# A change to a kernel

A Trainium2 kernel in raw Bass. Each change is traced through the code before it is run; then its result is given, and at the end why.

## The inputs

From the reference program:

~~~python
kernel_name = 'mk_audio_tower_d1_tok_audfeat256_r4_e2315c'
~~~

The reference program's inputs, by name, type and shape:

~~~text
x: float32 [32, 375, 64]
L0_tok_score_proj: float32 [64, 1]
L0_attn_qkv_w: float32 [192, 64]
L0_attn_qkv_b: float32 [192]
L0_attn_proj_w: float32 [64, 64]
L0_attn_proj_b: float32 [64]
L0_attn_logit_scale: float32 [8]
L0_attn_mlp1_w: float32 [96, 2]
L0_attn_mlp1_b: float32 [96]
L0_attn_mlp2_w: float32 [8, 96]
L0_attn_mlp2_b: float32 [8]
L0_ffn_gamma: float32 [64]
L0_ffn_beta: float32 [64]
L0_ffn_Wr: float32 [64, 8]
L0_ffn_br: float32 [8]
L0_ffn_W1: float32 [8, 64, 128]
L0_ffn_b1: float32 [8, 128]
L0_ffn_W2: float32 [8, 128, 64]
L0_ffn_b2: float32 [8, 64]
~~~

## The kernel

This version passes the check below. Parts that the changes do not touch are left out, as marked.

~~~python
import concourse.bass as bass
from concourse import mybir
from contextlib import ExitStack
B, N, C = 32, 375, 64
NSEL = N // 2
H, D = 8, 8
E, HID = 8, 128
META = 96
HALF = (NSEL + 1) // 2
LQ = 2 * HALF
REST = NSEL - HALF
TP, TC = 125, 3
REL = LQ + NSEL - 1
KSCALE = 16.0
WSCALE = 64.0
QW = 32
NCH, CB = 8, 4
CT = 2 * CB
EPS = 1e-5
MAGIC = float(0x5F3759DF)
class Batch:
    def __init__(self, pair, rest):
        self.pair, self.rest = pair, rest
    def __add__(self, d):
        return Batch(self.pair, self.rest + d)
    @property
    def n(self):
        return 2 * self.pair + self.rest
    @property
    def buf(self):
        return self.rest % 2
    @property
    def turn(self):
        return self.pair + self.rest // 2
    def within(self, count):
        return not isinstance(self.pair, int) or 0 <= self.n < count
def passed(eng, sem, value):
    if not isinstance(value, int) or value > 0:
        eng.wait_ge(sem, value)
def held(eng, sem, value, spare):
    passed(eng, sem, value)
    eng.sem_inc(spare, 1)
def audio_tower(nc, x, score_proj, qkv_w, qkv_b, proj_w, proj_b, logit_scale, mlp1_w, mlp1_b,
                mlp2_w, mlp2_b, gamma, beta, Wr, br, W1, b1, W2, b2, rel_log, out):
    f32, f16, i32 = mybir.dt.float32, mybir.dt.float16, mybir.dt.int32
    ALU, ACT, AX = mybir.AluOpType, mybir.ActivationFunctionType, mybir.AxisListType
    bias_dram = nc.dram_tensor("bias_scratch", (3, H, HALF, REL), f16, kind="Internal").ap()
    ctx = ExitStack()
    with ctx:
        def sb(name, shape, dt=f32):
            return ctx.enter_context(nc.sbuf_tensor(name, shape, dt))
        def ps(name, banks):
            return ctx.enter_context(nc.psum_tensor(name, [128, 512 * banks], f32))
        def sem(name):
            return ctx.enter_context(nc.semaphore(name))
        ident = sb("ident", [128, 128])
        ident16 = sb("ident16", [128, 128], f16)
        before = sb("before", [TP, TC, N])
# ... lines 59 to 61 left out
        wscore = sb("wscore", [TP, C])
        w_qkv = sb("w_qkv", [C + 1, 3 * C])
# ... lines 64 to 82 left out
        X = sb("X", [TP, 2, TC, C + 1])
        prod = sb("prod", [TP, TC, C])
# ... lines 85 to 91 left out
        mv = sb("mv", [HALF, 2, 2, 2])
        xn = sb("xn", [HALF, 2, C])
        xnT = sb("xnT", [C + 1, LQ])
        qkv = sb("qkv", [HALF, 2, 2, 3 * C])
        sq = sb("sq", [HALF, 2, 2 * C])
        nv = sb("nv", [HALF, 4 * H + 2])
        ni = sb("ni", [HALF, 4 * H + 2], i32)
        ny = sb("ny", [HALF, 4 * H + 2])
# ... lines 100 to 106 left out
        V = sb("V", [128, 2, 2, H, QW])
        P = sb("P", [128, 4, 4, LQ])
# ... lines 109 to 156 left out
        MA = ps("MA", 1)
        MB = ps("MB", 1)
        MA16 = MA[:, :].bitcast(f16)
        MC = s2[:, 1024:1536]
# ... lines 161 to 170 left out
        S = {n: sem(n) for n in names}
        (c_wscore, c_qkvw, c_qkvb, c_projw, c_projb, c_ls, c_rel, c_mlp, c_moe, c_moeb, const_pool, const_dve, const_act,
         const_pe, bias_stored, bias_loaded, score, ranks_row, rank_done, onehot_done, gathered,
         sel_out, gate_steps, xn_done, xnT_ready, xnT_out, qkv_ready, qkv_out,
         norm_steps, newton_done, stack_dve, stack_hi, max_clear, t1_ready, t1_out, v_done,
         s1_ready, neg_max, t2_ready, t2_out, s2_ready, exp_done, pv_done, oT_out, to_ready,
         on_done, onT_ready, onT_out, pr_ready, h_done, n_stat, n_pool, n_hi, xsT_ready, xsT_out,
         lg_ready, gates, th_done, h_ready, gelu_done, y_ready, y_dve, out_done0,
         out_done1) = [S[n] for n in names]
        x_loaded = [sem("x_loaded0"), sem("x_loaded1")]
        spare = sem("spare")
        out_done = [out_done0, out_done1]
        x_v = x.rearrange("b (p c) f -> b p c f", c=TC)
        FIRST, LAST = 2, B - 6
        def steps(eng, step):
            for t in range(-6, FIRST):
                step(Batch(0, t))
            with eng.Fori(FIRST // 2, LAST // 2) as k:
                step(Batch(k, 0))
                step(Batch(k, 1))
            for t in range(LAST, B + 1):
                step(Batch(0, t))
        def chunk_steps(eng, step):
            for c in range(-2, 2):
                step(Batch(0, c))
            with eng.Fori(1, (NCH - 2) // 2) as k:
                step(Batch(k, 0))
                step(Batch(k, 1))
            for c in range(NCH - 2, NCH):
                step(Batch(0, c))
        block = ctx.enter_context(nc.Block())
        @block.sync
        def _(sp):
            def load_x(b):
                passed(sp, gathered, b.n - 1)
                sp.dma_start(X[:, b.buf, :, 0:C], x_v[b.n, :, :, :]).then_inc(x_loaded[b.buf], 16)
            sp.dma_start(wscore[:, :], score_proj.rearrange("f o -> o f").broadcast_to([TP, C])).then_inc(c_wscore, 16)
            load_x(Batch(0, 0))
            load_x(Batch(0, 1))
# ... lines 210 to 222 left out
            def store(c):
                if not c.within(NCH):
                    return
                sp.wait_ge(y_dve, 24 * (c.n + 1))
                for half, rows in ((0, HALF), (1, REST)):
                    dst = out[bass.ds(c.n * CB, CB), half * HALF:half * HALF + rows, :].rearrange("b p f -> p b f")
                    src = yo[0:rows, c.buf, :, :].rearrange("p (b t) f -> p b t f", t=2)[:, :, half, :]
                    sp.dma_start(dst, src).then_inc(out_done[c.buf], 16)
# ... lines 231 to 234 left out
        def _(pool):
            nc.gpsimd.memset(ident[:, :], 0.0).then_inc(const_pool, 1)
            nc.gpsimd.memset(tiny[:, :], -1e-37).then_inc(const_pool, 1)
            nc.gpsimd.iota(place_i[:, :], pattern=[[1, LQ]], base=0, channel_multiplier=0).then_inc(const_pool, 1)
            nc.gpsimd.iota(prio_i[:, :], pattern=[[-1, E]], base=E, channel_multiplier=0).then_inc(const_pool, 1)
            pool.wait_ge(const_pool, 4)
            nc.gpsimd.affine_select(out=ident[:, :], in_=ident[:, :], compare_op=ALU.not_equal, fill=1.0,
                                    base=0, pattern=[[-1, 128]], channel_multiplier=1).then_inc(const_pool, 1)
            for c in range(TC):
                nc.gpsimd.affine_select(out=before[:, c, :], in_=tiny[:, :], compare_op=ALU.is_gt, fill=0.0,
                                        base=c, pattern=[[-1, TC], [-3, TP]],
                                        channel_multiplier=TC).then_inc(const_pool, 1)
            def newton(sems, count, base, y, v, t):
                for r in range(3):
                    nc.gpsimd.tensor_tensor(t, y, y, ALU.mult).then_inc(sems, 1)
                    pool.wait_ge(sems, base + 4 * r + 1)
                    nc.gpsimd.tensor_tensor(t, t, v, ALU.mult).then_inc(sems, 1)
                    held(pool, sems, base + 4 * r + 2, spare)
                    nc.gpsimd.tensor_scalar(t, t, -0.5, 1.5, ALU.mult, ALU.add).then_inc(sems, 1)
                    pool.wait_ge(sems, base + 4 * r + 3)
                    nc.gpsimd.tensor_tensor(y, y, t, ALU.mult).then_inc(sems, 1)
                    if r < 2 or count > 12:
                        pool.wait_ge(sems, base + 4 * r + 4)
            def step(t):
                b = t + 1
                if b.within(B):
                    pool.wait_ge(qkv_out, 2 * (b.n + 1))
                    held(pool, pv_done, 4 * (b.n - 1), spare)
                    for tile in range(2):
                        nc.gpsimd.tensor_copy(V[0:HALF, b.buf, tile, :, 0:D],
                                              qkv[:, b.buf, tile, 2 * C:3 * C].rearrange("p (h d) -> p h d", d=D)
                                              ).then_inc(v_done, 1)
                b = t + 2
                if b.within(B):
                    held(pool, t2_ready, b.n - 1, spare)
                    nc.gpsimd.memset(stack[:, b.buf, :, 0, :, 24:25].rearrange("p t h o -> p t (h o)"),
                                     0.0).then_inc(max_clear, 1)
                b = t + 5
                if b.within(B):
                    pool.wait_ge(rank_done, TC * (b.n + 1))
                    held(pool, gathered, b.n - 1, spare)
                    for c in range(TC):
                        nc.gpsimd.tensor_scalar(onehot[:, b.buf, c, :], place[:, :], rank[:, b.buf, c:c + 1],
                                                None, ALU.is_equal).then_inc(onehot_done, 1)
                turn = t + 4
                if turn.within(B + 1):
                    pool.wait_ge(norm_steps, 5 * (turn.n + 1))
                    newton(newton_done, 13, 13 * turn.n, ny[:, :], nv[:, :], nt[:, :])
                    passed(pool, stack_dve, 3 * turn.n - 5)
                    nc.gpsimd.tensor_tensor(qk_factor[:, :], ny[:, 0:4 * H],
                                            qk_scale[:, :, :, :].rearrange("p t q h -> p (t q h)"),
                                            ALU.mult).then_inc(newton_done, 1)
# ... lines 287 to 289 left out
            def bc(v):
                return v.rearrange("p (t o) -> p t o", o=1).broadcast_to([HALF, CT, C])
            def rows(v):
                return v.rearrange("p (o f) -> p o f", o=1).broadcast_to([HALF, CT, C])
# ... lines 294 to 322 left out
        def _(act):
            for half in range(2):
                act.dma_start(w_raw[:, half, :], qkv_w[half * META:(half + 1) * META, :]).then_inc(c_qkvw, 16)
            act.dma_start(w_qkv[C:C + 1, :], qkv_b.rearrange("(o n) -> o n", o=1)).then_inc(c_qkvb, 16)
            act.dma_start(wp_raw[:, :], proj_w).then_inc(c_projw, 16)
            act.dma_start(w_proj[C:C + 1, :], proj_b.rearrange("(o n) -> o n", o=1)).then_inc(c_projb, 16)
            act.dma_start(ls[:, :], logit_scale.rearrange("(o n) -> o n", o=1).broadcast_to([HALF, H])).then_inc(c_ls, 16)
            act.dma_start(rel[:, :], rel_log).then_inc(c_rel, 16)
            act.dma_start(m1t[:, :], mlp1_w.rearrange("m c -> c m"), allow_slow_non_contiguous=True).then_inc(c_mlp, 16)
            act.dma_start(m1b[:, :], mlp1_b.rearrange("(m o) -> m o", o=1)).then_inc(c_mlp, 16)
            act.dma_start(m2t[:, :], mlp2_w.rearrange("h m -> m h"), allow_slow_non_contiguous=True).then_inc(c_mlp, 16)
            act.dma_start(m2b[:, :], mlp2_b.rearrange("(o n) -> o n", o=1).broadcast_to([128, H])).then_inc(c_mlp, 16)
            act.wait_ge(c_mlp, 64)
            for r in range(2):
# ... lines 337 to 339 left out
            act.wait_ge(const_pe, 5)
            nc.scalar.activation(w_qkv[0:C, 0:META], MA[0:C, 0:META], ACT.Copy).then_inc(const_act, 1)
            nc.scalar.activation(w_qkv[0:C, META:2 * META], MA[0:C, META:2 * META], ACT.Copy).then_inc(const_act, 1)
            nc.scalar.activation(w_proj[0:C, :], MA[0:C, 192:192 + C], ACT.Copy).then_inc(const_act, 1)
            act.wait_ge(const_dve, 1)
            for half in range(2):
# ... lines 346 to 358 left out
            act.dma_start(b2raw[:, :], b2.rearrange("(o e) d -> o (e d)", o=1)).then_inc(c_moe, 16)
            act.dma_start(br_b[:, :], br.rearrange("(o n) -> o n", o=1).broadcast_to([HALF, E])).then_inc(c_moe, 16)
            act.dma_start(gam[:, :], gamma.rearrange("(o n) -> o n", o=1).broadcast_to([HALF, C])).then_inc(c_moe, 16)
            act.dma_start(bet[:, :], beta.rearrange("(o n) -> o n", o=1).broadcast_to([HALF, C])).then_inc(c_moe, 16)
            act.wait_ge(const_dve, 5)
            act.dma_start(bias_dram.rearrange("r h p w -> p (r h) w"),
                          dist16.rearrange("p r h w -> p (r h) w")).then_inc(bias_stored, 16)
            def exps(b, pair):
                if not b.within(B):
                    return
                rows = HALF - pair % 2
                passed(act, pv_done, 4 * (b.n - 1) + pair + 1)
                for k in range(2):
                    act.wait_ge(s2_ready, 8 * b.n + 2 * pair + k + 1)
                    nc.scalar.activation(P[0:rows, pair, 2 * k:2 * k + 2, :].rearrange("p j l -> p (j l)"),
                                         s2[0:rows, 512 * k:512 * k + 2 * LQ], ACT.Exp,
                                         scale=1.0 / KSCALE).then_inc(exp_done, 1)
            def step(t):
                b = t + (-1)
                if b.within(B):
                    act.wait_ge(pv_done, 4 * (b.n + 1))
                    passed(act, to_ready, b.n)
                    nc.scalar.activation(oT[:, :, :], MB[:, 0:2 * LQ].rearrange("p (g l) -> p g l", g=2),
                                         ACT.Copy).then_inc(oT_out, 1)
                b = t
                if b.within(B):
                    act.wait_ge(t2_ready, b.n + 1)
                    passed(act, s2_ready, 8 * b.n)
                    nc.scalar.activation(qT2[:, :, :], t2_view,
                                         ACT.Copy).then_inc(t2_out, 1)
                b = t + 4
                if b.within(B):
                    act.wait_ge(gathered, b.n + 1)
                    passed(act, gate_steps, 7 * b.n)
                    nc.scalar.activation(sel[:, :, :], MA[0:HALF, 0:2 * (C + 1)].rearrange("p (t f) -> p t f", t=2),
                                         ACT.Copy).then_inc(sel_out, 1)
                    act.wait_ge(sel_out, 2 * b.n + 1)
                    nc.scalar.activation(egate[:, :], sel[:, :, C], ACT.Exp, scale=-1.0).then_inc(sel_out, 1)
                exps(t, 0)
                b = t + (-1)
                if b.within(B):
                    act.wait_ge(onT_ready, b.n + 1)
                    passed(act, pr_ready, b.n)
                    nc.scalar.activation(onT[0:C, :], MB[0:C, 0:LQ], ACT.Copy).then_inc(onT_out, 1)
                exps(t, 1)
                b = t + 3
                if b.within(B):
                    act.wait_ge(xnT_ready, b.n + 1)
                    passed(act, qkv_ready, b.n)
                    nc.scalar.activation(xnT[0:C, :], MC[0:C, 0:LQ], ACT.Copy).then_inc(xnT_out, 1)
                exps(t, 2)
                b = t + 2
                if b.within(B):
                    act.wait_ge(stack_dve, 3 * b.n + 1)
                    passed(act, t2_ready, b.n - 1)
                    nc.scalar.activation(stack[:, b.buf, :, :, :, 0:D].rearrange("p t q h d -> p (t q h) d"),
                                         qn[:, :, :].rearrange("p t (g d) -> p (t g) d", d=D),
                                         ACT.Copy).then_inc(stack_hi, 1)
                    for qk, at in ((0, D), (1, 2 * D)):
                        nc.scalar.activation(stack[:, b.buf, :, qk, :, at:at + D],
                                             qn[:, :, qk * C:(qk + 1) * C].rearrange("p t (h d) -> p t h d", d=D),
                                             ACT.Copy).then_inc(stack_hi, 1)
                b = t + 3
                if b.within(B):
                    act.wait_ge(qkv_ready, b.n + 1)
                    passed(act, v_done, 2 * (b.n - 1))
                    passed(act, stack_dve, 3 * (b.n - 2) + 1)
                    pv = MC[0:HALF, 0:6 * C].rearrange("p (t f) -> p t f", t=2)
                    nc.scalar.activation(qkv[:, b.buf, :, :], pv, ACT.Copy).then_inc(qkv_out, 1)
                    passed(act, norm_steps, 5 * b.n + 1)
                    nc.scalar.activation(sq[:, :, :], pv[:, :, 0:2 * C], ACT.Square).then_inc(qkv_out, 1)
                exps(t, 3)
                b = t + 2
                if b.within(B):
                    act.wait_ge(t1_ready, b.n + 1)
                    passed(act, s1_ready, 8 * (b.n - 1))
                    nc.scalar.activation(qT1[:, b.buf, :, :], t1_view[:, 0, :, :],
                                         ACT.Copy).then_inc(t1_out, 1)
                    passed(act, s2_ready, 8 * (b.n - 1))
                    for hh in range(4):
                        q = slice(32 * hh, 32 * hh + 32)
                        nc.scalar.activation(kT[q, b.buf, :, hh, :],
                                             t1_view[q, 1, :, :],
                                             ACT.Copy).then_inc(t1_out, 1)
            steps(act, step)
            act.wait_ge(const_pe, 22)
            nc.scalar.activation(b1c[:, :], MB[:, 0:E], ACT.Copy).then_inc(const_act, 1)
            act.wait_ge(const_act, CONST_ACT + 1)
            def chunk(c):
                b = c + 2
                layer = c + 1
                for e in range(E):
# ... lines 451 to 457 left out
                    if e == 5 and b.within(NCH):
                        act.wait_ge(n_pool, 31 * b.n + 30)
                        passed(act, xsT_ready, b.n)
                        nc.scalar.activation(xs[:, :, 0:C], n_x[:, :, :], ACT.Copy).then_inc(n_hi, 1)
                if b.within(NCH):
                    act.wait_ge(xsT_ready, b.n + 1)
                    passed(act, h_ready, E * (b.n - 1))
                    passed(act, lg_ready, b.n - 1)
                    nc.scalar.activation(xsT[:, b.buf, :], MA16[:, 0:CT * HALF], ACT.Copy).then_inc(xsT_out, 1)
                    act.wait_ge(gates, 16 * b.n + 13)
                    nc.scalar.activation(th[:, :], dif[:, :], ACT.Tanh, scale=0.5).then_inc(th_done, 1)
            chunk_steps(act, chunk)
        @block.vector
        def _(dve):
            nc.vector.memset(bias_q[64:128, :, :, :], 0.0)
            nc.vector.memset(bias_k[64:128, :, :, :, :], 0.0)
            dve.wait_ge(c_ls, 16)
            nc.vector.tensor_scalar(ls[:, :], ls[:, :], LOG100, None, ALU.min).then_inc(const_dve, 1)
            dve.wait_ge(c_mlp, 64)
            nc.vector.tensor_scalar(m2bs[:, :], m2b[:, :], KSCALE, None, ALU.mult)
            nc.vector.tensor_copy(m2rep[:, :, :], m2t[:, :].rearrange("p (h o) -> p h o", o=1)
                                  .broadcast_to([META, H, 128])).then_inc(const_dve, 1)
            dve.wait_ge(const_act, 7 + 2 * H)
            nc.vector.tensor_copy(dist16[:, 0, :, :], dist[:, 0, :, :]).then_inc(const_dve, 1)
# ... lines 482 to 501 left out
            nc.vector.memset(V[0:HALF, :, :, :, D:D + 1].rearrange("p b t h o -> p (b t) (h o)"), 1.0).then_inc(const_dve, 1)
            def split_max(b, n):
                if not b.within(B):
                    return
                half, j = n // 4, n % 4
                dve.wait_ge(s1_ready, 8 * b.n + n + 1)
                nc.vector.tensor_reduce(stack[:, b.buf, half, 0, 2 * j:2 * j + 2, 24:25],
                                        s1[0:HALF, 512 * (n % 2):512 * (n % 2) + 2 * NSEL].rearrange("p (h m) -> p h m", h=2),
                                        AX.X, ALU.max, negate=True).then_inc(neg_max, 1)
            def step(t):
                squares = sq[:, :, :].rearrange("p t (g d) -> p (t g) d", d=D)
                scored, gated, turn, normed, last = t + 5, t + 4, t + 3, t + 2, t + (-1)
                if last.within(B):
                    dve.wait_ge(to_ready, last.n + 1)
                    to = MB[0:HALF, :].rearrange("p (g w) -> p g w", w=QW)
                    nc.vector.reciprocal(rz[:, :].rearrange("p (g o) -> p g o", o=1), to[:, :, D:D + 1]).then_inc(on_done, 1)
                    dve.wait_ge(on_done, 2 * last.n + 1)
                    nc.vector.tensor_tensor(on[:, :, :].rearrange("p t (g d) -> p (t g) d", d=D), to[:, :, 0:D],
                                            rz[:, :].rearrange("p (g o) -> p g o", o=1).broadcast_to([HALF, 16, D]),
                                            ALU.mult).then_inc(on_done, 1)
                if turn.within(B):
                    b = turn
                    dve.wait_ge(newton_done, 13 * b.n + 12)
                    passed(dve, xnT_ready, b.n)
                    for half in range(2):
                        nc.vector.tensor_scalar(xn[:, half, :], hsel[:, bass.ds(b.n, 1), half, :].rearrange("p o f -> p (o f)"),
                                                mv[:, b.buf, half, 0:1], ny[:, 4 * H + half:4 * H + half + 1], ALU.subtract,
                                                ALU.mult).then_inc(xn_done, 1)
                if normed.within(B):
                    b = normed
                    dve.wait_ge(newton_done, 13 * (b.n + 2))
                    passed(dve, stack_hi, 3 * b.n)
                    nc.vector.tensor_tensor(qn[:, :, :].rearrange("p t (g d) -> p t g d", d=D),
                                            qkv[:, b.buf, :, 0:2 * C].rearrange("p t (g d) -> p t g d", d=D),
                                            qk_factor[:, :].rearrange("p (t g o) -> p t g o", t=2, o=1).broadcast_to([HALF, 2, 2 * H, D]),
                                            ALU.mult).then_inc(stack_dve, 1)
                if gated.within(B):
                    b, k = gated, 7 * gated.n
                    dve.wait_ge(sel_out, 2 * (b.n + 1))
                    nc.vector.tensor_scalar(egate[:, :], egate[:, :], 1.0, None, ALU.add).then_inc(gate_steps, 1)
                    dve.wait_ge(gate_steps, k + 1)
                    nc.vector.reciprocal(gate[:, :], egate[:, :]).then_inc(gate_steps, 1)
                    dve.wait_ge(gate_steps, k + 2)
                    hb = hsel[:, bass.ds(b.n, 1), :, :].rearrange("p o t f -> p (o t) f")
                    nc.vector.tensor_tensor(hb, sel[:, :, 0:C],
                                            gate[:, :].rearrange("p (t o) -> p t o", o=1).broadcast_to([HALF, 2, C]),
                                            ALU.mult).then_inc(gate_steps, 1)
                if scored.within(B):
                    b = scored
                    dve.wait_ge(ranks_row, b.n + 1)
                    passed(dve, onehot_done, TC * (b.n - 1))
                    passed(dve, rank_done, TC * b.n)
                    for c in range(TC):
                        nc.vector.scalar_tensor_tensor(flags[:, c, :], MA[0:TP, 0:N], X[:, b.buf, c, C:C + 1],
                                                       before[:, c, :], ALU.subtract, ALU.is_gt,
                                                       accum_out=rank[:, b.buf, c:c + 1]).then_inc(rank_done, 1)
                if gated.within(B):
                    b, k = gated, 7 * gated.n
                    held(dve, gate_steps, k + 3, spare)
                    for half in range(2):
                        nc.vector.bn_stats(stats[:, half, :], hsel[:, bass.ds(b.n, 1), half, :].rearrange("p o f -> p (o f)")
                                           ).then_inc(gate_steps, 1)
                if gated.within(B):
                    held(dve, gate_steps, k + 5, spare)
                    for half in range(2):
                        nc.vector.bn_aggr(mv[:, gated.buf, half, :], stats[:, half, :]).then_inc(gate_steps, 1)
                if last.within(B):
                    dve.wait_ge(pr_ready, last.n + 1)
                    hb = hsel[:, bass.ds(last.n, 1), :, :].rearrange("p o t f -> p (o t f)")
                    nc.vector.tensor_tensor(hb, hb, MB[0:HALF, 0:2 * C], ALU.add).then_inc(h_done, 1)
                split_max(t + 1, 0)
                if (t + 6).within(B):
                    b = t + 6
                    dve.wait_ge(x_loaded[b.buf], 16 * (b.turn + 1))
                    nc.vector.tensor_tensor(prod[:, :, :], X[:, b.buf, :, 0:C],
                                            wscore[:, :].rearrange("p (o f) -> p o f", o=1).broadcast_to([TP, TC, C]),
                                            ALU.mult).then_inc(score, 1)
                split_max(t + 1, 1)
                if normed.within(B):
                    b = normed
                    dve.wait_ge(stack_hi, 3 * b.n + 1)
                    for qk, at in ((0, 2 * D), (1, D)):
                        nc.vector.tensor_tensor(stack[:, b.buf, :, qk, :, at:at + D],
                                                qn[:, :, qk * C:(qk + 1) * C].rearrange("p t (h d) -> p t h d", d=D),
                                                stack[:, b.buf, :, qk, :, 0:D], ALU.subtract).then_inc(stack_dve, 1)
                if (t + 6).within(B):
                    b = t + 6
                    dve.wait_ge(score, 2 * b.n + 1)
                    passed(dve, gathered, b.n - 1)
                    nc.vector.tensor_reduce(X[:, b.buf, :, C:C + 1], prod[:, :, :], AX.X, ALU.add).then_inc(score, 1)
                split_max(t + 1, 2)
                split_max(t + 1, 3)
                if (t + 4).within(B + 1):
                    b = t + 4
                    k = 5 * b.n
                    passed(dve, qkv_out, 2 * b.n)
                    passed(dve, newton_done, 13 * b.n)
                    nc.vector.tensor_reduce(nv[:, 0:4 * H].rearrange("p (g o) -> p g o", o=1), squares, AX.X,
                                            ALU.add).then_inc(norm_steps, 1)
                    passed(dve, gate_steps, 7 * (b.n + 1) if b.within(B) else 7 * B)
                    nc.vector.tensor_scalar(nv[:, 4 * H:4 * H + 2], mv[:, b.buf, :, 1], EPS, None,
                                            ALU.add).then_inc(norm_steps, 1)
                    dve.wait_ge(norm_steps, k + 1)
                    nc.vector.tensor_scalar(nv[:, 0:4 * H], nv[:, 0:4 * H], 1e-24, None, ALU.max).then_inc(norm_steps, 1)
                    dve.wait_ge(norm_steps, k + 3)
                    nc.vector.tensor_scalar(ni[:, :], nv[:, :].bitcast(i32), 1, None,
                                            ALU.logical_shift_right).then_inc(norm_steps, 1)
                    dve.wait_ge(norm_steps, k + 4)
                    nc.vector.tensor_scalar(ny[:, :].bitcast(i32), ni[:, :], -1.0, MAGIC, ALU.mult,
                                            ALU.add).then_inc(norm_steps, 1)
                split_max(t + 1, 4)
                split_max(t + 1, 5)
                split_max(t + 1, 6)
                split_max(t + 1, 7)
            dve.wait_ge(c_wscore, 16)
            steps(dve, step)
            dve.wait_ge(c_moe, 160)
            nc.vector.tensor_scalar(w1raw[:, :, :], w1raw[:, :, :], WSCALE, None, ALU.mult)
            nc.vector.tensor_scalar(wr_raw[:, :], wr_raw[:, :], WSCALE, None, ALU.mult).then_inc(const_dve, 1)
            dve.wait_ge(const_dve, CONST_DVE + 1)
            nc.vector.tensor_copy(w1s[:, :, 0, :], w1raw[:, :, :])
            nc.vector.tensor_copy(wrs[:, 0, :], wr_raw[:, :])
# ... lines 624 to 629 left out
            def guess(b, again):
# ... lines 631 to 638 left out
                dve.wait_ge(n_stat, k + 16)
                nc.vector.tensor_scalar(n_v[:, :], n_mv[:, :, 1], EPS, None, ALU.add).then_inc(n_stat, 1)
                dve.wait_ge(n_stat, k + 17)
                nc.vector.tensor_scalar(n_i[:, :], n_v[:, :].bitcast(i32), 1, None,
                                        ALU.logical_shift_right).then_inc(n_stat, 1)
                dve.wait_ge(n_stat, k + 18)
                nc.vector.tensor_scalar(n_y[:, :].bitcast(i32), n_i[:, :], -1.0, MAGIC, ALU.mult,
                                        ALU.add).then_inc(n_stat, 1)
            def combine(c, j):
                if not c.within(NCH):
# ... lines 649 to 653 left out
                nc.vector.tensor_tensor(yw[:, j % 2, :, :],
                                        s1[0:HALF, 512 * (j % 2):512 * (j % 2) + 512].rearrange("p (e d) -> p e d", e=E),
                                        wfull[:, c.buf, j, :].rearrange("p (e o) -> p e o", o=1).broadcast_to([HALF, E, C]),
                                        ALU.mult).then_inc(y_dve, 1)
                dve.wait_ge(y_dve, k + 1)
                nc.vector.tensor_reduce(yr[:, j % 2, :].rearrange("p (d o) -> p d o", o=1),
                                        yw[:, j % 2, :, :].rearrange("p e d -> p d e"), AX.X, ALU.add).then_inc(y_dve, 1)
                dve.wait_ge(y_dve, k + 2)
                hb = hsel[:, bass.ds(c.n * CB + j // 2, 1), j % 2, :].rearrange("p o f -> p (o f)")
                nc.vector.tensor_tensor(yo[:, c.buf, j, :], yr[:, j % 2, :], hb, ALU.add).then_inc(y_dve, 1)
            def b8(v):
                return v.rearrange("p (t o) -> p t o", o=1).broadcast_to([HALF, CT, E])
            def over_e(v):
                return v.rearrange("p (o e) -> p o e", o=1).broadcast_to([HALF, CT, E])
            def chunk(c):
# ... lines 669 to 681 left out
                if b.within(NCH):
                    k = 16 * b.n
                    dve.wait_ge(lg_ready, b.n + 1)
                    nc.vector.scalar_tensor_tensor(lg[:, :, :], MA[0:HALF, 0:CT * E].rearrange("p (t e) -> p t e", e=E),
                                                   1.0 / WSCALE, over_e(br_b[:, :]), ALU.mult, ALU.add).then_inc(gates, 1)
                    for r, (src, top, oh) in enumerate(((lg, top1, oh1), (lg2, top2, oh2))):
                        k += 6 * r
                        dve.wait_ge(gates, k + 1)
                        nc.vector.tensor_reduce(top[:, :].rearrange("p (t o) -> p t o", o=1), src[:, :, :], AX.X,
                                                ALU.max).then_inc(gates, 1)
                        dve.wait_ge(gates, k + 2)
                        nc.vector.tensor_tensor(eq[:, :, :], src[:, :, :], b8(top[:, :]), ALU.is_equal).then_inc(gates, 1)
# ... lines 694 to 716 left out
        def _(pe):
# ... lines 718 to 731 left out
            for n in range(2 * H):
# ... lines 733 to 735 left out
                mm(s2[:, 512 * (n % 4):512 * (n % 4) + REL], m2rep[:, h, :], hid[:, r * REL:(r + 1) * REL], start=True,
                   stop=True).then_inc(const_pe, 1)
            def row_max(b, n):
                if not b.within(B):
                    return
                half, j = n // 4, n % 4
                g, hh = j // 2, 2 * (j % 2)
                if n < 2:
                    pe.wait_ge(t1_out, 5 * b.n + 3 + 2 * n)
                passed(pe, neg_max, 8 * b.n + n - 1)
                o = s1[0:HALF, 512 * (n % 2):512 * (n % 2) + 2 * NSEL]
                mm(o, ident16[:, 0:HALF], bias_q[:, half, 2 * j:2 * j + 2, :].rearrange("p h m -> p (h m)"),
                   start=True, stop=False)
                mm(o.rearrange("p (h m) -> p h m", h=2), qT1[:, b.buf, g, half * HALF:(half + 1) * HALF],
                   kT[:, b.buf, g, hh:hh + 2, 0:NSEL], start=False, stop=True).then_inc(s1_ready, 1)
            def logits(b, u):
                if not b.within(B):
                    return
                g, tile, k = u // 4, u // 2 % 2, u % 2
                rows = HALF - tile
                if u == 0:
                    pe.wait_ge(t2_out, b.n + 1)
                passed(pe, exp_done, 8 * b.n + u - 1)
                at, h0 = 512 * k, 4 * g + 2 * k
                for part in range(2):
                    mm(s2[0:rows, at:at + 2 * LQ], ident16[:, 0:rows],
                       bias_k[:, tile, part, h0:h0 + 2, :].rearrange("p h l -> p (h l)"),
                       start=part == 0, stop=part == 1)
                for j in range(2):
                    last = mm(s2[0:rows, at + j * LQ:at + (j + 1) * LQ],
                              kT[:, b.buf, g, 2 * k + j, tile * HALF:tile * HALF + rows], qT2[:, g, :],
                              start=False, stop=True, skip_group_check=True)
                last.then_inc(s2_ready, 1)
            def weigh(b, u):
# ... lines 770 to 773 left out
                if u == 0:
                    pe.wait_ge(v_done, 2 * (b.n + 1))
                    passed(pe, h_done, b.n)
                for hh in range(4):
# ... lines 778 to 781 left out
            def step(t):
                b = t + 4
                if b.within(B):
                    pe.wait_ge(onehot_done, TC * (b.n + 1))
                    for half in range(2):
                        for c in range(TC):
                            last = mm(MA[0:HALF, half * (C + 1):(half + 1) * (C + 1)],
                                      onehot[:, b.buf, c, half * HALF:(half + 1) * HALF], X[:, b.buf, c, :],
                                      start=c == 0, stop=c == TC - 1)
                    last.then_inc(gathered, 1)
                b = t
                if b.within(B):
                    pe.wait_ge(neg_max, 8 * (b.n + 1))
                    pe.wait_ge(t1_out, 5 * min(b.n + 2, B) if isinstance(b.pair, int) else 5 * (b.n + 2))
                    for g in range(2):
                        for half in range(2):
                            last = nc.tensor.transpose(t2_view[:, g, half * HALF:(half + 1) * HALF],
                                                       stack[:, b.buf, half, 0, 4 * g:4 * g + 4, :].rearrange("p h w -> p (h w)"),
                                                       ident16[0:HALF, 0:HALF])
                    last.then_inc(t2_ready, 1)
                b = t + (-1)
                if b.within(B):
                    pe.wait_ge(oT_out, b.n + 1)
                    for half in range(2):
                        for g in range(2):
                            last = nc.tensor.transpose(MB[0:HALF, (2 * half + g) * 128:(2 * half + g + 1) * 128],
                                                       oT[:, g, half * HALF:(half + 1) * HALF], ident[:, :])
                    last.then_inc(to_ready, 1)
                logits(t, 0)
                logits(t, 1)
                b = t + (-1)
                if b.within(B):
                    held(pe, on_done, 2 * (b.n + 1), spare)
                    for half in range(2):
                        last = nc.tensor.transpose(MB[0:C, half * HALF:(half + 1) * HALF], on[:, half, :],
                                                   ident[0:HALF, 0:HALF])
                    last.then_inc(onT_ready, 1)
                logits(t, 2)
                b = t + 5
                if b.within(B):
                    pe.wait_ge(score, 2 * (b.n + 1))
                    passed(pe, sel_out, 2 * b.n - 1)
                    for c in range(TC):
                        last = nc.tensor.transpose(MA[0:TP, c * TP:(c + 1) * TP],
                                                   X[:, b.buf, c, C:C + 1].broadcast_to([TP, TP]), ident[0:TP, 0:TP])
                    last.then_inc(ranks_row, 1)
                logits(t, 3)
                b = t + 3
                if b.within(B):
                    passed(pe, qkv_out, 2 * b.n)
                    held(pe, xn_done, 2 * (b.n + 1), spare)
                    for half in range(2):
                        last = nc.tensor.transpose(MC[0:C, half * HALF:(half + 1) * HALF], xn[:, half, :],
                                                   ident[0:HALF, 0:HALF])
                    last.then_inc(xnT_ready, 1)
                b = t + (-1)
                if b.within(B):
                    pe.wait_ge(onT_out, b.n + 1)
                    for half in range(2):
                        last = mm(MB[0:HALF, half * C:(half + 1) * C], onT[:, half * HALF:(half + 1) * HALF], w_proj[:, :],
                                  start=True, stop=True)
                    last.then_inc(pr_ready, 1)
                logits(t, 4)
                logits(t, 5)
                b = t + 3
                if b.within(B):
                    pe.wait_ge(xnT_out, b.n + 1)
                    for half in range(2):
                        last = mm(MC[0:HALF, half * 3 * C:(half + 1) * 3 * C], xnT[:, half * HALF:(half + 1) * HALF],
                                  w_qkv[:, :], start=True, stop=True)
                    last.then_inc(qkv_ready, 1)
                logits(t, 6)
                logits(t, 7)
                row_max(t + 1, 0)
                row_max(t + 1, 1)
                weigh(t, 0)
                row_max(t + 1, 2)
                b = t + 2
                if b.within(B):
                    pe.wait_ge(stack_dve, 3 * (b.n + 1))
                    pe.wait_ge(stack_hi, 3 * (b.n + 1))
                    pe.wait_ge(max_clear, b.n + 1)
                    passed(pe, t2_out, b.n - 1)
# ... lines 865 to 886 left out
            pe.wait_ge(h_done, B)
            nc.tensor.transpose(MB[:, 0:E], b1raw[:, :], ident[0:E, 0:E]).then_inc(const_pe, 1)
            pe.wait_ge(const_dve, CONST_DVE + 3)
            def first(c, e):
                if not c.within(NCH):
                    return
                if e == 0:
                    pe.wait_ge(xsT_out, c.n + 1)
                passed(pe, gelu_done, E * c.n + e - 1)
                for k in range(2):
                    at = 1024 * (e % 2) + 512 * k
                    for part in range(2):
                        last = mm(s2[:, at:at + 376], w1s[:, e, part, :], xsT[:, c.buf, 376 * k:376 * (k + 1)],
                                  start=part == 0, stop=part == 1)
                last.then_inc(h_ready, 1)
# ... lines 902 to 933 left out
CONST_DVE = 7
CONST_ACT = 7 + 2 * H
_INS = ["x", "L0_tok_score_proj", "L0_attn_qkv_w", "L0_attn_qkv_b", "L0_attn_proj_w", "L0_attn_proj_b",
# ... lines 937 to 939 left out
def kernel(**inputs):
# ... lines 941 to 948 left out
    for name in _INS:
        a = np.ascontiguousarray(inputs[name])
        arrays[f"in_{name}_dram"] = a
        args.append(nc.dram_tensor(f"in_{name}_dram", a.shape, mybir.dt.from_np(a.dtype), kind="ExternalInput").ap())
    arrays["rel_log_dram"] = rel_log
    args.append(nc.dram_tensor("rel_log_dram", rel_log.shape, mybir.dt.float32, kind="ExternalInput").ap())
    args.append(nc.dram_tensor("out_dram", (B, NSEL, C), mybir.dt.float32, kind="ExternalOutput").ap())
# ... lines 956 to 959 left out
~~~

## The check

Each version is built for the chip and then run in the instruction-level simulator with its race detector on. The run must end, and the outputs must be finite and agree with the reference within bounds. A version can fail by a data race, a semaphore race, a deadlock, NaN or inf, wrong values, a read of memory that it has not written, or a refusal by the build. The simulator fills memory that was never written with NaN and refuses most reads of bytes that still belong to an earlier tile.

## Change 1, to the kernel above

~~~diff
--- before.py
+++ after.py
@@ -183,7 +183,7 @@
         x_v = x.rearrange("b (p c) f -> b p c f", c=TC)
         FIRST, LAST = 2, B - 6
         def steps(eng, step):
-            for t in range(-6, FIRST):
+            for t in range(-5, FIRST):
                 step(Batch(0, t))
             with eng.Fori(FIRST // 2, LAST // 2) as k:
                 step(Batch(k, 0))
@@ -395,6 +395,11 @@
                     act.wait_ge(sel_out, 2 * b.n + 1)
                     nc.scalar.activation(egate[:, :], sel[:, :, C], ACT.Exp, scale=-1.0).then_inc(sel_out, 1)
                 exps(t, 0)
+                b = t + 3
+                if b.within(B):
+                    act.wait_ge(xnT_ready, b.n + 1)
+                    passed(act, qkv_ready, b.n)
+                    nc.scalar.activation(xnT[0:C, :], MC[0:C, 0:LQ], ACT.Copy).then_inc(xnT_out, 1)
                 b = t + (-1)
                 if b.within(B):
                     act.wait_ge(onT_ready, b.n + 1)
@@ -403,9 +408,13 @@
                 exps(t, 1)
                 b = t + 3
                 if b.within(B):
-                    act.wait_ge(xnT_ready, b.n + 1)
-                    passed(act, qkv_ready, b.n)
-                    nc.scalar.activation(xnT[0:C, :], MC[0:C, 0:LQ], ACT.Copy).then_inc(xnT_out, 1)
+                    act.wait_ge(qkv_ready, b.n + 1)
+                    passed(act, v_done, 2 * (b.n - 1))
+                    passed(act, stack_dve, 3 * (b.n - 2) + 1)
+                    pv = MC[0:HALF, 0:6 * C].rearrange("p (t f) -> p t f", t=2)
+                    nc.scalar.activation(qkv[:, b.buf, :, :], pv, ACT.Copy).then_inc(qkv_out, 1)
+                    passed(act, norm_steps, 5 * b.n + 1)
+                    nc.scalar.activation(sq[:, :, :], pv[:, :, 0:2 * C], ACT.Square).then_inc(qkv_out, 1)
                 exps(t, 2)
                 b = t + 2
                 if b.within(B):
@@ -418,15 +427,6 @@
                         nc.scalar.activation(stack[:, b.buf, :, qk, :, at:at + D],
                                              qn[:, :, qk * C:(qk + 1) * C].rearrange("p t (h d) -> p t h d", d=D),
                                              ACT.Copy).then_inc(stack_hi, 1)
-                b = t + 3
-                if b.within(B):
-                    act.wait_ge(qkv_ready, b.n + 1)
-                    passed(act, v_done, 2 * (b.n - 1))
-                    passed(act, stack_dve, 3 * (b.n - 2) + 1)
-                    pv = MC[0:HALF, 0:6 * C].rearrange("p (t f) -> p t f", t=2)
-                    nc.scalar.activation(qkv[:, b.buf, :, :], pv, ACT.Copy).then_inc(qkv_out, 1)
-                    passed(act, norm_steps, 5 * b.n + 1)
-                    nc.scalar.activation(sq[:, :, :], pv[:, :, 0:2 * C], ACT.Square).then_inc(qkv_out, 1)
                 exps(t, 3)
                 b = t + 2
                 if b.within(B):
@@ -511,6 +511,18 @@
             def step(t):
                 squares = sq[:, :, :].rearrange("p t (g d) -> p (t g) d", d=D)
                 scored, gated, turn, normed, last = t + 5, t + 4, t + 3, t + 2, t + (-1)
+                if (t + 5).within(B):
+                    b = t + 5
+                    dve.wait_ge(x_loaded[b.buf], 16 * (b.turn + 1))
+                    passed(dve, score, 2 * b.n)
+                    nc.vector.tensor_tensor(prod[:, :, :], X[:, b.buf, :, 0:C],
+                                            wscore[:, :].rearrange("p (o f) -> p o f", o=1).broadcast_to([TP, TC, C]),
+                                            ALU.mult).then_inc(score, 1)
+                if (t + 5).within(B):
+                    b = t + 5
+                    dve.wait_ge(score, 2 * b.n + 1)
+                    passed(dve, gathered, b.n - 1)
+                    nc.vector.tensor_reduce(X[:, b.buf, :, C:C + 1], prod[:, :, :], AX.X, ALU.add).then_inc(score, 1)
                 if last.within(B):
                     dve.wait_ge(to_ready, last.n + 1)
                     to = MB[0:HALF, :].rearrange("p (g w) -> p g w", w=QW)
@@ -555,27 +567,43 @@
                         nc.vector.scalar_tensor_tensor(flags[:, c, :], MA[0:TP, 0:N], X[:, b.buf, c, C:C + 1],
                                                        before[:, c, :], ALU.subtract, ALU.is_gt,
                                                        accum_out=rank[:, b.buf, c:c + 1]).then_inc(rank_done, 1)
+                if (t + 4).within(B + 1):
+                    b, p = t + 4, 5 * (t + 4).n
+                    passed(dve, qkv_out, 2 * b.n)
+                    passed(dve, newton_done, 13 * b.n)
+                    nc.vector.tensor_reduce(nv[:, 0:4 * H].rearrange("p (g o) -> p g o", o=1), squares, AX.X,
+                                            ALU.add).then_inc(norm_steps, 1)
                 if gated.within(B):
                     b, k = gated, 7 * gated.n
                     held(dve, gate_steps, k + 3, spare)
                     for half in range(2):
                         nc.vector.bn_stats(stats[:, half, :], hsel[:, bass.ds(b.n, 1), half, :].rearrange("p o f -> p (o f)")
                                            ).then_inc(gate_steps, 1)
+                if (t + 4).within(B + 1):
+                    dve.wait_ge(norm_steps, p + 1)
+                    nc.vector.tensor_scalar(nv[:, 0:4 * H], nv[:, 0:4 * H], 1e-24, None, ALU.max).then_inc(norm_steps, 1)
                 if gated.within(B):
                     held(dve, gate_steps, k + 5, spare)
                     for half in range(2):
                         nc.vector.bn_aggr(mv[:, gated.buf, half, :], stats[:, half, :]).then_inc(gate_steps, 1)
+                if (t + 4).within(B + 1):
+                    b = t + 4
+                    passed(dve, gate_steps, 7 * (b.n + 1) if b.within(B) else 7 * B)
+                    nc.vector.tensor_scalar(nv[:, 4 * H:4 * H + 2], mv[:, b.buf, :, 1], EPS, None,
+                                            ALU.add).then_inc(norm_steps, 1)
                 if last.within(B):
                     dve.wait_ge(pr_ready, last.n + 1)
                     hb = hsel[:, bass.ds(last.n, 1), :, :].rearrange("p o t f -> p (o t f)")
                     nc.vector.tensor_tensor(hb, hb, MB[0:HALF, 0:2 * C], ALU.add).then_inc(h_done, 1)
+                if (t + 4).within(B + 1):
+                    dve.wait_ge(norm_steps, p + 3)
+                    nc.vector.tensor_scalar(ni[:, :], nv[:, :].bitcast(i32), 1, None,
+                                            ALU.logical_shift_right).then_inc(norm_steps, 1)
                 split_max(t + 1, 0)
-                if (t + 6).within(B):
-                    b = t + 6
-                    dve.wait_ge(x_loaded[b.buf], 16 * (b.turn + 1))
-                    nc.vector.tensor_tensor(prod[:, :, :], X[:, b.buf, :, 0:C],
-                                            wscore[:, :].rearrange("p (o f) -> p o f", o=1).broadcast_to([TP, TC, C]),
-                                            ALU.mult).then_inc(score, 1)
+                if (t + 4).within(B + 1):
+                    dve.wait_ge(norm_steps, p + 4)
+                    nc.vector.tensor_scalar(ny[:, :].bitcast(i32), ni[:, :], -1.0, MAGIC, ALU.mult,
+                                            ALU.add).then_inc(norm_steps, 1)
                 split_max(t + 1, 1)
                 if normed.within(B):
                     b = normed
@@ -584,31 +612,8 @@
                         nc.vector.tensor_tensor(stack[:, b.buf, :, qk, :, at:at + D],
                                                 qn[:, :, qk * C:(qk + 1) * C].rearrange("p t (h d) -> p t h d", d=D),
                                                 stack[:, b.buf, :, qk, :, 0:D], ALU.subtract).then_inc(stack_dve, 1)
-                if (t + 6).within(B):
-                    b = t + 6
-                    dve.wait_ge(score, 2 * b.n + 1)
-                    passed(dve, gathered, b.n - 1)
-                    nc.vector.tensor_reduce(X[:, b.buf, :, C:C + 1], prod[:, :, :], AX.X, ALU.add).then_inc(score, 1)
                 split_max(t + 1, 2)
                 split_max(t + 1, 3)
-                if (t + 4).within(B + 1):
-                    b = t + 4
-                    k = 5 * b.n
-                    passed(dve, qkv_out, 2 * b.n)
-                    passed(dve, newton_done, 13 * b.n)
-                    nc.vector.tensor_reduce(nv[:, 0:4 * H].rearrange("p (g o) -> p g o", o=1), squares, AX.X,
-                                            ALU.add).then_inc(norm_steps, 1)
-                    passed(dve, gate_steps, 7 * (b.n + 1) if b.within(B) else 7 * B)
-                    nc.vector.tensor_scalar(nv[:, 4 * H:4 * H + 2], mv[:, b.buf, :, 1], EPS, None,
-                                            ALU.add).then_inc(norm_steps, 1)
-                    dve.wait_ge(norm_steps, k + 1)
-                    nc.vector.tensor_scalar(nv[:, 0:4 * H], nv[:, 0:4 * H], 1e-24, None, ALU.max).then_inc(norm_steps, 1)
-                    dve.wait_ge(norm_steps, k + 3)
-                    nc.vector.tensor_scalar(ni[:, :], nv[:, :].bitcast(i32), 1, None,
-                                            ALU.logical_shift_right).then_inc(norm_steps, 1)
-                    dve.wait_ge(norm_steps, k + 4)
-                    nc.vector.tensor_scalar(ny[:, :].bitcast(i32), ni[:, :], -1.0, MAGIC, ALU.mult,
-                                            ALU.add).then_inc(norm_steps, 1)
                 split_max(t + 1, 4)
                 split_max(t + 1, 5)
                 split_max(t + 1, 6)
@@ -808,6 +813,22 @@
                                                        oT[:, g, half * HALF:(half + 1) * HALF], ident[:, :])
                     last.then_inc(to_ready, 1)
                 logits(t, 0)
+                b = t + 3
+                if b.within(B):
+                    passed(pe, qkv_out, 2 * b.n)
+                    held(pe, xn_done, 2 * (b.n + 1), spare)
+                    for half in range(2):
+                        last = nc.tensor.transpose(MC[0:C, half * HALF:(half + 1) * HALF], xn[:, half, :],
+                                                   ident[0:HALF, 0:HALF])
+                    last.then_inc(xnT_ready, 1)
+                b = t + 5
+                if b.within(B):
+                    pe.wait_ge(score, 2 * (b.n + 1))
+                    passed(pe, sel_out, 2 * b.n - 1)
+                    for c in range(TC):
+                        last = nc.tensor.transpose(MA[0:TP, c * TP:(c + 1) * TP],
+                                                   X[:, b.buf, c, C:C + 1].broadcast_to([TP, TP]), ident[0:TP, 0:TP])
+                    last.then_inc(ranks_row, 1)
                 logits(t, 1)
                 b = t + (-1)
                 if b.within(B):
@@ -817,23 +838,14 @@
                                                    ident[0:HALF, 0:HALF])
                     last.then_inc(onT_ready, 1)
                 logits(t, 2)
-                b = t + 5
-                if b.within(B):
-                    pe.wait_ge(score, 2 * (b.n + 1))
-                    passed(pe, sel_out, 2 * b.n - 1)
-                    for c in range(TC):
-                        last = nc.tensor.transpose(MA[0:TP, c * TP:(c + 1) * TP],
-                                                   X[:, b.buf, c, C:C + 1].broadcast_to([TP, TP]), ident[0:TP, 0:TP])
-                    last.then_inc(ranks_row, 1)
+                b = t + 3
+                if b.within(B):
+                    pe.wait_ge(xnT_out, b.n + 1)
+                    for half in range(2):
+                        last = mm(MC[0:HALF, half * 3 * C:(half + 1) * 3 * C], xnT[:, half * HALF:(half + 1) * HALF],
+                                  w_qkv[:, :], start=True, stop=True)
+                    last.then_inc(qkv_ready, 1)
                 logits(t, 3)
-                b = t + 3
-                if b.within(B):
-                    passed(pe, qkv_out, 2 * b.n)
-                    held(pe, xn_done, 2 * (b.n + 1), spare)
-                    for half in range(2):
-                        last = nc.tensor.transpose(MC[0:C, half * HALF:(half + 1) * HALF], xn[:, half, :],
-                                                   ident[0:HALF, 0:HALF])
-                    last.then_inc(xnT_ready, 1)
                 b = t + (-1)
                 if b.within(B):
                     pe.wait_ge(onT_out, b.n + 1)
@@ -843,13 +855,6 @@
                     last.then_inc(pr_ready, 1)
                 logits(t, 4)
                 logits(t, 5)
-                b = t + 3
-                if b.within(B):
-                    pe.wait_ge(xnT_out, b.n + 1)
-                    for half in range(2):
-                        last = mm(MC[0:HALF, half * 3 * C:(half + 1) * 3 * C], xnT[:, half * HALF:(half + 1) * HALF],
-                                  w_qkv[:, :], start=True, stop=True)
-                    last.then_inc(qkv_ready, 1)
                 logits(t, 6)
                 logits(t, 7)
                 row_max(t + 1, 0)
~~~

### Trace

1. The diff in order.
- `steps`: the prologue starts at t = -5 instead of -6, on every engine that uses it.
- ACT: the `xnT` copy (t+3) moves ahead of the `onT` copy. The `qkv`/`sq` pair (t+3) moves from before `exps(t, 3)` to before `exps(t, 2)`. Touches MC, `xnT_out`, `qkv_out`.
- DVE: the two score instructions go from batch t+6 to t+5, at the top of the step, with a new `passed(dve, score, 2 * b.n)`.
- DVE: the five norm instructions are spread between the flags and `split_max(t + 1, 1)`; max now precedes the `mv` add; `k` becomes `p`.
- PE: xnT transposes and rank transposes move after `logits(t, 0)`, and the QKV matmul after `logits(t, 2)`.

2. Does dropping t = -6 lose work? At -6, the printed offsets reach batch 0 only through DVE's old t+6. The others reach t+5 at most (Pool onehot, PE ranks, DVE flags), which is -1 at -6. The new score block gives batch 0 at -5, batch 6 at t = 1, batches 7..30 in the Fori (t = 2..25) and 31 at t = 26. Every batch is scored once. Sync's lines 210 to 222 are left out. A load at t+8 inside this Fori would index 33, and `within` does not filter a symbolic pair, so such a load cannot be in the passing code. A remaining dependence on -6 is not shown.

3. X buffers. For Batch(k,0)+5: rest 5, buf 1, turn k+2, n = 2k+5, and batch 2k+5 is the (k+3)rd load of buffer 1, so 16(k+3) is right. The next load of a buffer waits for `gathered`, and that gather depends through ranks and onehot on the score wait. One load per semaphore is in flight.

4. `prod` and column C. The product waits score >= 2n, so the previous reduce has finished reading `prod`. The reduce waits 2n+1 for the product. Its write of column C waits `gathered` >= n-1, which covers batch n-2 in that buffer, whose flags and rank transposes precede the gather by `rank_done`, `onehot_done` and PE order. The flags now read column C in the same DVE step. The Trainium skill says that the DRAIN does not make a same-engine read after write safe. Here `dve.wait_ge(ranks_row, b.n + 1)` closes it, since PE waits `score` >= 2(n+1) before those transposes.

5. MA. At step t PE gathers t+4, ACT copies `sel`, then ranks of t+5 overwrite MA. The rank wait is 2(t+5)-1 = 2t+9, and the copy of t+4 is increment 2(t+4)+1 = 2t+9. It fits. The gather in step t+1 waits `onehot_done` for t+5, hence all flag reads. At t = -5 the score comes after DVE's `const_act` wait, so ACT's constant reads of MA are ordered before it.

6. MC. Transpose t+3 waits `qkv_out` >= 2(t+3), both reads of t+2. ACT waits `xnT_ready`; the QKV matmul waits `xnT_out`; ACT then waits `qkv_ready`. The chain is whole in the new order. MC is s2's third bank; logits use the first two, so the overlap with them is in other banks. The t1/t2 views are left out; their order relative to the QKV matmul on PE is unchanged.

7. Overwrites by the earlier qkv copy. `qkv[:, b.buf]` for t+3 replaces t+1. `v_done` >= 2(t+2) covers V of t+1, which Pool does first in step t after pv_done 4t, all from PE's step t-1. `stack_dve` >= 3(t+1)+1 is qn of t+1, from DVE's step t-1. The square waits `norm_steps` >= 5(t+3)+1.

8. Is that still the reader of `sq`? Index n now issues reduce, max, mv add, shift, ny. The reduce remains increment 5n+1. Index t+3 reads sq of t+2 in DVE's step t-1, so the square of t+3 follows it.

9. The new norm counts. Max waits p+1, the reduce. Shift waits p+3: reduce, max and add all complete. ny waits p+4. Pool waits 5(n+1), unchanged. The swapped pair touches columns 0..31 and 32..33 of `nv`, disjoint. The mv add waits `gate_steps` >= 7(n+1), both bn_aggr of batch n. `k` is no longer overwritten between the gated blocks. At t = 28, index 32, the gated blocks are skipped, `p` = 160 is set and 7B is used.

10. Early writes of nv and ny. The reduce waits newton_done >= 13(t+4), so Pool has finished index t+3, qk_factor included. `xn` reads ny earlier on DVE; before ny is rewritten, DVE has waited `ranks_row`, whose transposes now follow the xnT transposes that waited `xn_done`. qn's read of `qk_factor` is guarded on Pool by 3(t+4)-5 = 3t+7, exactly qn of t+2.

11. Deadlock question: DVE now stops at the norm reduce for qkv_out 2(t+4), produced in the same step t, before h_done and all split_max. Follow it. PE: gather t+4, t2 transposes (neg_max from DVE's step t-1), to_ready, logits 0. xnT needs xn_done, issued by DVE after the score block's waits (`gathered` >= t+4, which PE has issued), to_ready and newton index t+3. Ranks need score (DVE top) and sel. logits 1. onT needs on_done, also early. logits 2 needs exp_done 8t+1, and ACT's exps(t,0) needs only logits 0 and 1. QKV needs xnT_out, which ACT issues right after exps(t,0). Then logits 3, needing 8t+2.

12. ACT: exps(t,0), xnT, onT (onT_ready after logits 1; pr_ready for t-2), exps(t,1) needing s2_ready 8t+4, that is logits 3, which PE reaches after QKV; then qkv and sq. No wait on this path needs h_done or split_max of step t. DVE's gated wait needs sel and its flags need ranks_row, both ahead. So the reduce is released.

13. After it: h_done waits pr_ready, PE after logits 3 and onT_out, reached. `weigh` waits h_done >= t, batches to t-1; partly left out. logits 7 needs 8t+6, exps(t,2). ACT then does stack_hi, which needs qn (early on DVE), then exps(t,3). split_max 0 waits row_max 0, whose t1_out is from step t-1. split_max 1 precedes the residuals as before, and PE's row_max 0 and 1 are not held by them, since their neg_max is from DVE's step t-1.

14. Ends. At t = -4, index 0, the reduce reads `sq` before any square, at the same step as in the passing code; its initialisation must be in left-out constant lines, before `steps`. At t = -3, idx 1 waits qkv_out 2: QKV of batch 0 is at t+3 = 0, same step, with newton index 0 released in step -4. At t = 28, qkv_out 64 exists, so the tail ends.

15. Legality: every moved instruction keeps its operands and engine; no buffer grows. The DVE loop gains one wait expression.

16. No fault was found. The riskiest change is the DVE wait on qkv_out in the middle of the step, closed by PE's QKV now following `logits(t, 2)` and ACT's copy preceding `exps(t, 2)`. The riskiest new read is column C in the flags, closed by `dve.wait_ge(ranks_row, b.n + 1)`. The remainder of doubt lies in left-out sync and PE lines. The forecast is a pass.

Verdict before the run: it passes the check (chance of passing: 88 in 100).

### Result

The version passed the check.

## Why change 1 passed

A near version failed with a data race:

~~~text
RaceCondition: Single-core race (core 0)
WRITE(prod) without proper synchronization with prior op READ(prod) which is DVE instruction #25, but this WRITE is only synchronized with DVE instructions through #24.
Prior Instruction I-2301 : DVE TensorReduce wait:S[score]>=1 out=[dt.float32@X_set+64:[[390, 125], [65, 3]]] in=[dt.float32@prod_set:[[192, 125], [64, 3], [1, 64]]] op=AluOpType.add axis=AxisListType.X  update:S[score]++1
Current Instruction I-2303 : DVE TensorTensor wait:S[x_loaded1]>=16 out=[dt.float32@prod_set:[[192, 125], [1, 192]]] in=[dt.float32@X_set+195:[[390, 125], [65, 3], [1, 64]], dt.float32@wscore_set:[[64, 125], [0, 3], [1, 64]]] op=AluOpType.mult  update:S[score]++1
~~~

From that version to this one:

~~~diff
--- before.py
+++ after.py
@@ -184,5 +184,5 @@
         FIRST, LAST = 2, B - 6
         def steps(eng, step):
-            for t in range(-6, FIRST):
+            for t in range(-5, FIRST):
                 step(Batch(0, t))
             with eng.Fori(FIRST // 2, LAST // 2) as k:
@@ -512,12 +512,13 @@
                 squares = sq[:, :, :].rearrange("p t (g d) -> p (t g) d", d=D)
                 scored, gated, turn, normed, last = t + 5, t + 4, t + 3, t + 2, t + (-1)
-                if (t + 6).within(B):
-                    b = t + 6
+                if (t + 5).within(B):
+                    b = t + 5
                     dve.wait_ge(x_loaded[b.buf], 16 * (b.turn + 1))
+                    passed(dve, score, 2 * b.n)
                     nc.vector.tensor_tensor(prod[:, :, :], X[:, b.buf, :, 0:C],
                                             wscore[:, :].rearrange("p (o f) -> p o f", o=1).broadcast_to([TP, TC, C]),
                                             ALU.mult).then_inc(score, 1)
-                if (t + 6).within(B):
-                    b = t + 6
+                if (t + 5).within(B):
+                    b = t + 5
                     dve.wait_ge(score, 2 * b.n + 1)
                     passed(dve, gathered, b.n - 1)
~~~

The weakest place is the single `prod` buffer: each new product overwrites what the previous batch's reduce reads, on the same engine. The near version puts the product at the top of the step at `t + 6`. The message's `wait:S[x_loaded1]>=16` belongs to batch 1 (buffer 1). Its product, I-2303, covers DVE instructions only through #24, while batch 0's reduce, I-2301, is #25. The x_loaded wait says nothing about that reduce.

The passing version adds `passed(dve, score, 2 * b.n)`. For batch 1 that is `score` >= 2, reached only when batch 0's reduce completes. Moving to `t + 5` also orders it. Batch 0's flags then come between the reduce and the next product, and `dve.wait_ge(ranks_row, b.n + 1)` follows PE's `pe.wait_ge(score, 2 * (b.n + 1))`. Either one alone should suffice; neither alone was run.

In the original kernel the product stood after the flags, so the same ranks_row chain covered it. The deciding rule comes from the message: issue order on DVE does not complete a prior read. The Trainium skill's passage on the DRAIN names only the same-engine read after write, not this write after read.

On a chip. No chip run of this version is shown, and a pass in the simulator leaves that open.

The trace in hindsight. The forecast was right. Step 4 decided it: `score` >= 2n means the earlier reduce has finished reading `prod`.

Step 9 says "`k` is no longer overwritten between the gated blocks". It never was: the old `k = 5 * b.n` stood after all three gated blocks; `p` keeps that so.

Step 10 says "before ny is rewritten, DVE has waited `ranks_row`". At t = 27 and 28 `scored` is 32 and 33, so that wait is absent. There `passed(dve, qkv_out, 2 * b.n)`, 62 and 64, closes it through the xnT transposes.

Step 2 (sync loads), step 6 (t1/t2 views), step 13 (`weigh`) and step 14 (`sq` initialisation) leaned on left-out lines. The pass settles these doubts for the simulator only.

To carry over. When a single-buffered product and its reduce move to another place in a DVE step, check that some wait before the next product covers the previous reduce, since a wait met on the way in the old place may no longer lie between them.
